# A change to a kernel

A Trainium2 kernel in Tile for eight cores. Each change is traced through the code before it is run; then its result is given, and at the end why.

## The inputs

From the reference program:

~~~python
kernel_name = 'mk_seq_postln_d1_jaxref_r4_a0f94d'
_drawn_inputs = setup_float32
def setup_float32(seed: int=0):
    np.random.seed(seed)
    _w = jnp.asarray
    def _L0_attn_setup():
        import math
        import jax, jax.numpy as jnp
        import numpy as np
        D = 256
        NH = 16
        DH = D // NH
        def _rope(q, k, base=10000.0):
            half = q.shape[-1] // 2
            freqs = jnp.arange(half, dtype=q.dtype) / half
            theta = 1.0 / base ** freqs
            t = jnp.arange(q.shape[-2], dtype=q.dtype)
            ang = t[:, None] * theta[None, :]
            cos = jnp.cos(ang)[None, None, :, :]
            sin = jnp.sin(ang)[None, None, :, :]
            def rot(x):
                x1, x2 = (x[..., :half], x[..., half:])
                return jnp.concatenate([x1 * cos - x2 * sin, x1 * sin + x2 * cos], axis=-1)
            return (rot(q), rot(k))
        key = jax.random.key(0)
        k1, k2, k3 = jax.random.split(key, 3)
        x = jax.random.normal(k1, (2, 512, D), dtype=jnp.float32)
        s = 1.0 / math.sqrt(D)
        W_qkv = jax.random.normal(k2, (D, 3 * D), dtype=jnp.float32) * s
        W_o = jax.random.normal(k3, (D, D), dtype=jnp.float32) * s
        return {'x': x, 'W_qkv': W_qkv, 'W_o': W_o}
    _L0_attn_in = _L0_attn_setup()
    def _L0_ffn_setup():
        import jax, jax.numpy as jnp
        import numpy as np
        IN_DIM = 256
        OUT_DIM = 256
        NUM_EXPERTS = 8
        TOP_K = 2
        key = jax.random.key(0)
        ks = jax.random.split(key, 5)
        s = 1.0 / np.sqrt(IN_DIM)
        x = jax.random.normal(ks[0], (4, 512, IN_DIM), dtype=jnp.float32)
        Wg = jax.random.uniform(ks[1], (IN_DIM, NUM_EXPERTS), jnp.float32, -s, s)
        bg = jnp.zeros((NUM_EXPERTS,), jnp.float32)
        We = jax.random.uniform(ks[2], (NUM_EXPERTS, OUT_DIM, IN_DIM), jnp.float32, -s, s)
        be = jax.random.uniform(ks[3], (NUM_EXPERTS, OUT_DIM), jnp.float32, -s, s)
        return {'x': x, 'Wg': Wg, 'bg': bg, 'We': We, 'be': be}
    _L0_ffn_in = _L0_ffn_setup()
    _d = {'L0_attn_x': _L0_attn_in['x'], 'L0_attn_W_qkv': _L0_attn_in['W_qkv'], 'L0_attn_W_o': _L0_attn_in['W_o'], 'L0_ffn_Wg': _L0_ffn_in['Wg'], 'L0_ffn_bg': _L0_ffn_in['bg'], 'L0_ffn_We': _L0_ffn_in['We'], 'L0_ffn_be': _L0_ffn_in['be']}
    _x0 = _d['L0_attn_x']
    _d['L0_attn_x'] = jax.random.normal(jax.random.fold_in(jax.random.key(0), 1), (16, 1024, 256), dtype=_x0.dtype)
    del _x0
    return _d
def setup_float32(seed=0):
    import zlib
    import numpy as np
    out = dict(_drawn_inputs(seed))
    spreads = {'L0_ffn_bg': (0.0, 0.1)}
    factors = {}
    for name, (base, spread) in spreads.items():
        noise = np.random.default_rng([zlib.crc32(name.encode()), seed]).standard_normal(out[name].shape)
        drawn = base * np.exp(spread * noise) if base else spread * noise
        out[name] = jnp.asarray(drawn.astype(out[name].dtype))
    for name, factor in factors.items():
        out[name] = (out[name] * factor).astype(out[name].dtype)
    return out
def setup_inputs():
    return {k: jnp.asarray(v).astype(jnp.bfloat16) for k, v in setup_float32(0).items()}
~~~

## The kernel

This version passes the check below.

~~~python
import numpy as np
import ml_dtypes
import concourse.bass as bass
import concourse.tile as tile
from concourse import mybir
from concourse.mybir import ActivationFunctionType as AF
from concourse.mybir import AluOpType as ALU
BF = mybir.dt.bfloat16
F32 = mybir.dt.float32
NB, T, D, NH, NE = 2, 1024, 256, 16, 8
LO, HI = 1e-30, 1e20
NT = T // 128
ET = mybir.EngineType
ORDERED = {ET.PE, ET.DVE, ET.Activation, ET.Pool, ET.SP}
def input_shard_spec():
    return {"L0_attn_x": (("core_a", "core_b", "hbm"), None, None)}
def _const_table():
    p = np.arange(128)
    d = p % 16
    theta = 1.0 / (10000.0 ** ((d // 2) / 8.0))
    ang = np.arange(T)[None, :] * theta[:, None]
    cos = np.cos(ang)
    sin = np.where(d % 2 == 0, -1.0, 1.0)[:, None] * np.sin(ang)
    ident = np.eye(128)
    small = ident
    even = ((p // 16) % 2 == 0).astype(np.float64)
    msk = np.stack([even, 1.0 - even], axis=1)
    return (
        np.concatenate([small, msk], axis=1).astype(ml_dtypes.bfloat16),
        np.concatenate([cos, sin], axis=1).astype(ml_dtypes.bfloat16),
    )
def kernel(tc, ins, outs):
    nc = tc.nc
    x_in, wqkv_in, wo_in = ins["L0_attn_x"], ins["L0_attn_W_qkv"], ins["L0_attn_W_o"]
    wg_in, bg_in, we_in, be_in = ins["L0_ffn_Wg"], ins["L0_ffn_bg"], ins["L0_ffn_We"], ins["L0_ffn_be"]
    out = outs[0]
    small_np, cs_np = _const_table()
    small_d = nc.inline_tensor(small_np, name="small_consts")
    cs_d = nc.inline_tensor(cs_np, name="rope_consts")
    PSUM = bass.MemoryType.PSUM
    with (
        tc.tile_pool(name="const", bufs=1) as cp,
        tc.tile_pool(name="work", bufs=5) as wp,
        tc.tile_pool(name="probs", bufs=23) as pp,
        tc.tile_pool(name="dram", bufs=1, space=bass.MemoryType.DRAM) as dp,
        tc.tile_pool(name="ps_s", bufs=3, space=PSUM) as ps_s,
        tc.tile_pool(name="ps_m", bufs=2, space=PSUM) as ps_m,
    ):
        wqk = pp.tile([128, 2, 512], BF, tag="p", name="wqk")
        wvv = cp.tile([128, 2, 256], BF, name="wvv")
        wsw = pp.tile([128, 2, 512], BF, tag="p", name="wsw")
        wpm = cp.tile([128, 2, 512], BF, name="wpm")
        sm = cp.tile([128, 128 + 2], BF, name="sm")
        cs = cp.tile([128, 2, T], BF, name="cs")
        wox = cp.tile([128, 2, 264], BF, name="wox")
        wo = wox[:, :, 0:256]
        wg = cp.tile([128, 2, NE], BF, name="wg")
        be = cp.tile([NE, D], BF, name="be")
        bgr = cp.tile([1, NE], BF, name="bgr")
        weT = cp.tile([128, 2, NE, D], BF, name="weT")
        xv = [x_in[b].rearrange("(t p) d -> p t d", p=128) for b in range(NB)]
        xs = [cp.tile([128, NT, 264], BF, name=f"x{b}") for b in range(NB)]
        for b in range(NB):
            nc.gpsimd.memset(xs[b][:, :, 256:264], 0.0)
        we_nat = [pp.tile([128, 2, 2, D], BF, tag="p", name="we") for _ in range(4)]
        nc.sync.dma_start(out=xs[0][:, 0:2, 0:256], in_=xv[0][:, 0:2, :])
        nc.scalar.dma_start(out=wqk[:], in_=wqkv_in[:, 0:512].rearrange("(k p) o -> p k o", p=128))
        nc.scalar.dma_start(out=wvv[:], in_=wqkv_in[:, 512:768].rearrange("(k p) o -> p k o", p=128))
        nc.sync.dma_start(out=sm[:], in_=small_d[:, :])
        csv = cs_d[:, :].rearrange("p (c t) -> p c t", c=2)
        nc.scalar.dma_start(out=cs[:, :, 0:256], in_=csv[:, :, 0:256])
        nc.scalar.dma_start(out=cs[:, :, 256:T], in_=csv[:, :, 256:T])
        for c in range(1, 4):
            nc.sync.dma_start(out=xs[0][:, 2 * c : 2 * c + 2, 0:256], in_=xv[0][:, 2 * c : 2 * c + 2, :])
        nc.sync.dma_start(out=wo, in_=wo_in[:, :].rearrange("(k p) o -> p k o", p=128))
        nc.sync.dma_start(out=wg[:], in_=wg_in[:, :].rearrange("(k p) e -> p k e", p=128))
        nc.sync.dma_start(out=be[:], in_=be_in[:, :])
        nc.sync.dma_start(out=bgr[:], in_=bg_in[:].unsqueeze(0))
        wev = we_in[:, :, :].rearrange("e (c p) i -> p e c i", p=128)
        for i in range(4):
            nc.sync.dma_start(out=we_nat[i][:], in_=wev[:, 2 * i : 2 * i + 2, :, :])
        for c in range(4):
            nc.sync.dma_start(out=xs[1][:, 2 * c : 2 * c + 2, 0:256], in_=xv[1][:, 2 * c : 2 * c + 2, :])
        ident = sm[:, 0:128]
        mskb = sm[:, 128:130]
        msk = cp.tile([128, 2], F32, name="msk")
        neg1 = cp.tile([128, 128], BF, name="neg1")
        warm = cp.tile([128, 1], F32, name="warm")
        mhalf = cp.tile([128, 1], F32, name="mhalf")
        gs = cp.tile([128, 2, NE], F32, name="gs")
        nc.gpsimd.memset(neg1[:], -1.0)
        nc.gpsimd.memset(mhalf[:], -0.5)
        nc.vector.memset(warm[:], 0.0)
        nc.scalar.activation(warm[:], warm[:], AF.Exp)
        xT = [cp.tile([128, 2, T], BF, name=f"xT{b}") for b in range(NB)]
        qT = [cp.tile([128, 2, T], BF, name=f"qT{b}") for b in range(NB)]
        kM = [[cp.tile([128, 2, T], BF, name=f"k{m}{b}") for m in range(2)] for b in range(NB)]
        va = [cp.tile([128, NT, NH, 17], BF, name=f"va{b}") for b in range(NB)]
        for b in range(NB):
            nc.gpsimd.memset(va[b][:, :, :, 16:17], 1.0)
        rdx = cp.tile([128, NB * NT * NH + 2], F32, name="rden")
        rden = rdx[:, 0 : NB * NT * NH].rearrange("p (t h) -> p t h", h=NH)
        obufs = {}
        every = dp.tile([8, NB * NT, 128, D], BF, name="every")
        wv = wqk[:].rearrange("p k (h s d) -> p k h s d", s=2, d=8)
        pv = wpm[:].rearrange("p k (h d s) -> p k h d s", s=2, d=8)
        sv = wsw[:].rearrange("p k (h d s) -> p k h d s", s=2, d=8)
        for k in range(2):
            for i in range(2):
                nc.vector.tensor_copy(pv[:, k, :, :, i], wv[:, k, :, i, :])
                (nc.gpsimd if i else nc.vector).tensor_copy(sv[:, k, :, :, i], wv[:, k, :, 1 - i, :])
        nc.vector.tensor_copy(msk[:], mskb)
        LAT, DLAT, SAFE = 220.0, 130.0, 450.0
        clk = dict(pe=0.0, dve=0.0, pool=0.0, act=0.0)
        bank = [0.0, 0.0]
        INF = float("inf")
        ents = []
        running = []
        nest = [0]
        class Ent:
            def __init__(self, gen, prio, long=False):
                self.gen, self.prio, self.alive = gen, prio, True
                self.nxt = next(gen)
                ents.append(self)
        final = []
        def resume(e):
            running.append(e)
            try:
                e.nxt = next(e.gen)
            except StopIteration:
                e.alive = False
                ents.remove(e)
            running.remove(e)
        def fill_dve(until):
            if nest[0]:
                return
            nest[0] += 1
            while True:
                best = None
                for e in ents:
                    if e.nxt[0] == "dve" and e not in running:
                        st = max(clk["dve"], e.nxt[1])
                        if best is None or (st, e.prio()) < best[:2]:
                            best = (st, e.prio(), e)
                if tail[0] and best is not None:
                    for e in ents:
                        if e in final and e.nxt[0] == "dve" and e not in running and e.nxt[1] < best[0] + best[2].nxt[2]:
                            best = (max(clk["dve"], e.nxt[1]), 0, e)
                if best is None or best[0] + best[2].nxt[2] > until + 60:
                    break
                resume(best[2])
            nest[0] -= 1
        def dve(cost, after):
            fill_dve(after)
            clk["dve"] = max(clk["dve"], after) + cost
            return clk["dve"]
        def pool(cost, after):
            clk["pool"] = max(clk["pool"], after) + cost
            return clk["pool"]
        TICK, HOT, WANT = 3413.0, 3060.0, 1.15
        ticks = {-1: 0.0}
        lag = [0.0]
        def idle_to(t):
            if t > clk["pe"]:
                lag[0] += (t - clk["pe"]) * WANT
                clk["pe"] = t
        def pe(cost, cols=None):
            cols = 1.9 * cost if cols is None else cols
            n = int(clk["pe"] // TICK)
            took = cost if ticks.get(n - 1, 0.0) >= HOT else 1.6 * cost
            clk["pe"] += took
            n = int(clk["pe"] // TICK)
            ticks[n] = ticks.get(n, 0.0) + cols
            lag[0] = max(lag[0] + took * WANT - cols, -600.0)
            return clk["pe"]
        def mtile(shape, dtype, name):
            i = min(range(len(bank)), key=lambda n: bank[n])
            assert bank[i] < INF
            bank[i] = INF
            if i < 2:
                return ps_m.tile(shape, dtype, tag="m", name=name), i
            return ps_s.tile(shape, dtype, tag="s", name=name), i
        spare = [None, 0.0]
        def warm_mm(out, n):
            nc.tensor.matmul(out, lhsT=neg1[:], rhs=cs[:, 0, 0:n], start=True, stop=True, skip_group_check=True)
            lag[0] = min(lag[0], 2000.0)
            return pe(n / 1.93, n)
        def keep_warm(limit):
            if tail[0] or lag[0] < limit:
                return
            if spare[0] is not None and spare[1] <= clk["pe"]:
                warm_mm(spare[0][:, 0, :, :], 512)
            elif min(bank) <= clk["pe"]:
                w, i = mtile([128, 512], F32, "warmup")
                bank[i] = warm_mm(w[:], 512)
        def free(i, t):
            bank[i] = t + 300.0
        longs = [0]
        tail = [False]
        def qkv(b, c):
            early = b == 0 and c == 0
            double = b == 0 and c < 2
            eng = nc.vector if double else nc.gpsimd
            sl = slice(c * 256, (c + 1) * 256)
            seq = list(due)
            prior = seq[: max(0, seq.index((b, c)) - 1)] if (b, c) in seq else []
            yield "pe", 0.0, 270.0, True, False, lambda: not any(key in chunk and chunk[key].alive for key in prior)
            tp, bk = mtile([128, 2, 256], BF, "tp")
            for i in range(2):
                for k in range(2):
                    nc.tensor.transpose(tp[:, k, i * 128 : (i + 1) * 128], xs[b][:, 2 * c + i, k * 128 : (k + 1) * 128], ident)
            t = pe(270)
            if early:
                nc.scalar.copy(xT[b][:, :, sl], tp[:])
                t += 700
            else:
                nc.vector.tensor_copy(xT[b][:, :, sl], tp[:])
                t = dve(330, t + LAT)
            free(bk, t)
            tx = t + LAT
            kr = wp.tile([128, 2, 256], BF, tag="kr", name="kr", bufs=2)
            raws = []
            tk = [0.0, 0.0]
            for s in range(2):
                for h in range(2 if double else 1):
                    yield "pe", tx, 270.0, True
                    ps, bk = mtile([128, 2, 256], F32, "ab")
                    for v in range(2):
                        w, g = ((wpm, wsw)[v], h) if double else (wpm, v)
                        col = s * 256 + g * 128
                        if v:
                            yield "pe", 0.0, 270.0, False
                        for k in range(2):
                            nc.tensor.matmul(ps[:, v, :], lhsT=w[:, k, col : col + 128], rhs=xT[b][:, k, sl], start=k == 0, stop=k == 1)
                        t = pe(265)
                    if double:
                        tt = wp.tile([128, 2, 256], BF, tag="rt", name="rt", bufs=2)
                        t = dve(600, t + LAT)
                        nc.vector.tensor_tensor(out=tt[:], in0=ps[:], in1=cs[:, :, sl], op=ALU.mult)
                        free(bk, t)
                        dst = kr[:, h, :] if s else qT[b][:, h, sl]
                        eng.tensor_tensor(out=dst, in0=tt[:, 0, :], in1=tt[:, 1, :], op=ALU.add)
                        tk[s] = dve(200, t + DLAT)
                    else:
                        raw = wp.tile([128, 2, 256], BF, tag="raw", name="raw", bufs=4)
                        t = dve(600, t + LAT)
                        nc.vector.tensor_copy(raw[:], ps[:])
                        free(bk, t)
                        swp = wp.tile([128, 2, 256], BF, tag="swp", name="swp", bufs=4)
                        for i in range(2):
                            nc.sync.dma_start(out=swp[i::2], in_=raw[1 - i :: 2])
                        raws.append((raw, swp, t + 3500))
            yield "pe", tx, 270.0, True
            ps, bk = mtile([128, 2, 256], F32, "vp")
            for i in range(2):
                tt = 2 * c + i
                if i:
                    yield "pe", 0.0, 270.0, False
                for k in range(2):
                    nc.tensor.matmul(ps[:, i, :], lhsT=xT[b][:, k, tt * 128 : (tt + 1) * 128], rhs=wvv[:, k, :], start=k == 0, stop=k == 1)
                t = pe(265)
            if early:
                t += 900
            else:
                t = dve(600, t + LAT)
            (nc.scalar.copy if early else nc.vector.tensor_copy)(va[b][:, 2 * c : 2 * c + 2, :, 0:16], ps[:].rearrange("p i (h d) -> p i h d", d=16))
            free(bk, t)
            for s, (raw, swp, ts) in enumerate(raws):
                tt = wp.tile([128, 2, 2, 256], BF, tag="rt2", name="rt2", bufs=2)
                for v, src in ((0, raw), (1, swp)):
                    yield "dve", ts if v else 0.0, 335.0
                    t = dve(335, ts if v else 0.0)
                    nc.vector.tensor_tensor(out=tt[:, v], in0=src[:], in1=cs[:, v : v + 1, sl].to_broadcast([128, 2, 256]), op=ALU.mult)
                eng.tensor_tensor(out=kr[:] if s else qT[b][:, :, sl], in0=tt[:, 0], in1=tt[:, 1], op=ALU.add)
                tk[s] = pool(1105, t + LAT)
            for m in range(2):
                yield "dve", tk[1] + LAT, 265.0
                dve(265, tk[1] + LAT)
                nc.vector.tensor_scalar(out=kM[b][m][:, :, sl], in0=kr[:], scalar1=msk[:, m : m + 1], scalar2=None, op0=ALU.mult)
        def prep():
            for e in range(NE):
                yield "pe", 0.0, 270.0, True
                tp, bk = mtile([128, 2, 256], BF, "wt")
                for oc in range(2):
                    for k in range(2):
                        nc.tensor.transpose(tp[:, k, oc * 128 : (oc + 1) * 128], we_nat[e // 2][:, e % 2, oc, k * 128 : (k + 1) * 128], ident)
                t = dve(331, pe(270) + LAT)
                nc.vector.tensor_copy(weT[:, :, e, :], tp[:])
                free(bk, t)
        def prep_gate():
            woT = pp.tile([128, 2, 256], BF, tag="p", name="woT")
            yield "pe", 0.0, 270.0, True
            tp, bk = mtile([128, 2, 256], BF, "wt")
            for oc in range(2):
                for k in range(2):
                    nc.tensor.transpose(tp[:, oc, k * 128 : (k + 1) * 128], wo[:, k, oc * 128 : (oc + 1) * 128], ident)
            t = dve(331, pe(270) + LAT)
            nc.vector.tensor_copy(woT[:], tp[:])
            free(bk, t)
            yield "pe", t + SAFE, 200.0, True
            ps, bk = mtile([128, 4, NE], F32, "gp")
            for k in range(2):
                for oc in range(2):
                    nc.tensor.matmul(ps[:, k, :], lhsT=woT[:, oc, k * 128 : (k + 1) * 128], rhs=wg[:, oc, :], start=oc == 0, stop=oc == 1)
            for k in range(2):
                nc.tensor.matmul(ps[:, 2, :], lhsT=neg1[:], rhs=wg[:, k, :], start=k == 0, stop=k == 1)
            nc.tensor.matmul(ps[:, 3, :], lhsT=neg1[0:1, :], rhs=bgr[0:1, :], start=True, stop=True)
            t = dve(160, pe(200) + LAT)
            nc.vector.tensor_copy(wox[:, :, 256:264], ps[:, 0:2])
            nc.vector.tensor_copy(gs[:], ps[:, 2:4])
            free(bk, t)
        def pv_work(b, t, P, tr):
            n = max(1, 14 // (t + 1))
            order = [0, 1, 2, 3, 8, 9, 10, 11, 4, 5, 6, 7, 12, 13, 14, 15]
            cost = 17.0 * (t + 1)
            yield "pe", tr[0], cost * n, True, True
            pvb, bk = mtile([128, 512], F32, "pv")
            pv = pvb[:, 0 : NH * 17].rearrange("p (h d) -> p h d", d=17)
            longs[0] += 1
            for hi, h in enumerate(order):
                if hi and (hi % n == 0 or hi == 8):
                    if lag[0] > 300 and not tail[0]:
                        warm_mm(pvb[:, 272:512], 240)
                    yield "pe", tr[hi // 8], cost * n, False
                g, j, par = h // 8, (h % 8) // 2, h % 2
                for kb in range(t + 1):
                    nc.tensor.matmul(pv[:, h, :], lhsT=P[kb][j // 2][:, j % 2, g * 2 + par, :], rhs=va[b][:, kb, h, :], start=kb == 0, stop=kb == t)
                pe(cost, cost)
                if hi % 8 == 7:
                    held[0] -= t + 1
            pv_end(b, t, pv, bk)
            longs[0] -= 1
        def pv_end(b, t, pv, bk):
            bt = b * NT + t
            td = dve(165, clk["pe"] + LAT)
            nc.vector.reciprocal(rden[:, bt, :], pv[:, :, 16])
            ybf = wp.tile([128, NH, 16], BF, name="ybf")
            td = dve(335, td + DLAT)
            nc.vector.tensor_tensor(out=ybf[:], in0=pv[:, :, 0:16], in1=rden[:, bt, :].unsqueeze(2).to_broadcast([128, NH, 16]), op=ALU.mult)
            free(bk, td)
            normed[0] += 1
            if normed[0] == NB * NT - 1:
                Ent(guard_most(td), lambda: 9)
            if normed[0] == NB * NT:
                Ent(guard(td), lambda: 9)
            post_q.append((bt, post_work(b, t, ybf, td + SAFE)))
            admit()
        last = {}
        normed = [0]
        def guard_most(t):
            end = (NB * NT - 1) * NH
            for i, op in enumerate((ALU.max, ALU.min)):
                yield "dve", t, 310.0
                dve(310, t)
                nc.vector.tensor_reduce(out=rdx[:, end + NH + i : end + NH + i + 1], in_=rdx[:, 0:end], op=op, axis=mybir.AxisListType.X)
        def guard(t):
            end = (NB * NT - 1) * NH
            rv = rdx[:, end : end + NH + 2]
            ext = wp.tile([128, 2], F32, name="ext", bufs=1)
            yield "dve", t, 160.0
            nc.vector.tensor_reduce(out=ext[:, 0:1], in_=rv, op=ALU.max, axis=mybir.AxisListType.X)
            nc.vector.tensor_reduce(out=ext[:, 1:2], in_=rv, op=ALU.min, axis=mybir.AxisListType.X)
            t1 = dve(160, t)
            yield "dve", t1 + DLAT, 140.0
            nc.vector.tensor_scalar(out=ext[:, 0:1], in0=ext[:, 0:1], scalar1=HI, scalar2=None, op0=ALU.is_le)
            nc.vector.tensor_scalar(out=ext[:, 1:2], in0=ext[:, 1:2], scalar1=LO, scalar2=None, op0=ALU.is_ge)
            t1 = dve(140, t1 + DLAT)
            yield "dve", t1 + DLAT, 70.0
            t1 = dve(70, t1 + DLAT)
            nc.vector.tensor_tensor(out=oblast[:, D : D + 1], in0=ext[:, 0:1], in1=ext[:, 1:2], op=ALU.mult)
        def judge():
            good = wp.tile([128, 1], BF, name="good", bufs=1)
            nc.vector.tensor_reduce(out=good[:], in_=lastslot[:, :, D], op=ALU.min, axis=mybir.AxisListType.X)
            ps, bk = mtile([1, 1], F32, "flag")
            nc.tensor.matmul(ps[:], lhsT=good[:], rhs=neg1[:, 0:1], start=True, stop=True)
            nc.vector.tensor_copy(verdict[:], ps[:])
        def pv_last(b, t, P, kbs, tr):
            first, final = len(kbs) > 1, len(kbs) == 1
            for n, kb in enumerate(kbs):
                yield "pe", tr[kb], 275.0, first and n == 0, False, lambda: first or not last["ent"].alive
                if first and n == 0:
                    last["pv"], last["bk"] = mtile([128, NH, 17], F32, "pv")
                for h in range(NH):
                    g, j, par = h // 8, (h % 8) // 2, h % 2
                    nc.tensor.matmul(
                        last["pv"][:, h, :],
                        lhsT=P[kb][j // 2][:, j % 2, g * 2 + par, :],
                        rhs=va[b][:, kb, h, :],
                        start=first and n == 0 and h == 0,
                        stop=final,
                        skip_group_check=True,
                    )
                pe(275, 275)
            held[0] -= 2 * len(kbs)
            if final:
                pv_end(b, t, last["pv"], last["bk"])
        def post_work(b, t, ybf, tr):
            bt = b * NT + t
            yield "pe", tr, 140.0, True
            yf = ybf[:].rearrange("p h d -> p (h d)")
            tp, bk = mtile([128, 2, 128], BF, "yt")
            for k in range(2):
                nc.tensor.transpose(tp[:, k, :], yf[:, k * 128 : (k + 1) * 128], ident)
            yT = wp.tile([128, 2, 128], BF, name="yT")
            t1 = dve(200, pe(140) + LAT)
            nc.vector.tensor_copy(yT[:], tp[:])
            free(bk, t1)
            yield "pe", t1 + SAFE, 330.0, True
            r, bk = mtile([128, 264], F32, "r")
            tsl = slice(t * 128, (t + 1) * 128)
            for k in range(2):
                nc.tensor.matmul(r[:], lhsT=yT[:, k, :], rhs=wox[:, k, :], start=k == 0, stop=False, skip_group_check=True)
            for k in range(2):
                nc.tensor.matmul(r[:, 256:264], lhsT=xT[b][:, k, tsl], rhs=wg[:, k, :], start=False, stop=k == 1, skip_group_check=True)
            rb = wp.tile([128, 264], F32, name="rb")
            t1 = dve(340, pe(330) + LAT)
            nc.vector.tensor_tensor(out=rb[:], in0=r[:], in1=xs[b][:, t, :], op=ALU.add)
            free(bk, t1)
            st = wp.tile([128, 6], F32, name="st")
            mv = wp.tile([128, 2], F32, name="mv")
            rs = wp.tile([128, 1], F32, name="rs")
            yield "dve", t1 + DLAT, 335.0
            t1 = dve(335, t1 + DLAT)
            nc.vector.bn_stats(st[:], rb[:, 0:256])
            yield "dve", t1 + DLAT, 80.0
            t1 = dve(80, t1 + DLAT)
            nc.vector.bn_aggr(mv[:], st[:])
            yield "dve", t1 + DLAT, 70.0
            t1 = dve(70, t1 + DLAT)
            rstd(rs, mv)
            tr = pool(505, t1 + LAT)
            lg = wp.tile([128, NE], F32, name="lg")
            yield "dve", t1, 140.0
            dve(140, t1)
            nc.vector.scalar_tensor_tensor(out=lg[:], in0=gs[:, 0, :], scalar=mv[:, 0:1], in1=rb[:, 256:264], op0=ALU.mult, op1=ALU.add)
            yield "dve", tr + LAT, 140.0
            t1 = dve(140, tr + LAT)
            nc.vector.scalar_tensor_tensor(out=lg[:], in0=lg[:], scalar=rs[:], in1=gs[:, 1, :], op0=ALU.mult, op1=ALU.subtract)
            m8 = wp.tile([128, 8], F32, name="m8")
            yield "dve", t1 + DLAT, 80.0
            t1 = dve(80, t1 + DLAT)
            nc.vector.max(m8[:], lg[:])
            nm = wp.tile([128, 1], F32, name="nm")
            yield "dve", t1 + DLAT, 70.0
            t1 = dve(70, t1 + DLAT)
            nc.vector.tensor_scalar(out=nm[:], in0=m8[:, 0:1], scalar1=-1.0, scalar2=None, op0=ALU.mult)
            x1 = wp.tile([128, 256], BF, name="x1")
            yield "dve", tr + LAT, 325.0
            tx = dve(325, tr + LAT)
            nc.vector.tensor_scalar(out=x1[:], in0=rb[:, 0:256], scalar1=mv[:, 0:1], scalar2=rs[:], op0=ALU.subtract, op1=ALU.mult)
            ge = wp.tile([128, NE], F32, name="ge")
            yield "act", t1 + LAT, 195.0
            clk["act"] = max(clk["act"], t1 + LAT) + 195
            t1 = clk["act"]
            nc.scalar.activation(ge[:], lg[:], AF.Exp, bias=nm[:], scale=1.0)
            gsum = wp.tile([128, 1], F32, name="gsum")
            gw = wp.tile([128, NE], F32, name="gw")
            yield "dve", t1 + LAT, 140.0
            t1 = dve(140, t1 + LAT)
            nc.vector.scalar_tensor_tensor(out=gw[:], in0=lg[:], scalar=m8[:, 1:2], in1=ge[:], op0=ALU.is_ge, op1=ALU.mult, accum_out=gsum[:])
            yield "dve", t1 + DLAT, 75.0
            t1 = dve(75, t1 + DLAT)
            nc.vector.reciprocal(gsum[:], gsum[:])
            gb = wp.tile([128, NE], BF, name="gb")
            ac = wp.tile([128, 256], F32, name="ac")
            final_tile = bt == NB * NT - 1
            if final_tile:
                x1T = wp.tile([128, 2, 128], BF, name="x1T")
                yield "pe", tx + SAFE, 140.0, True
                x1p, bk = mtile([128, 2, 128], BF, "x1p")
                for k in range(2):
                    nc.tensor.transpose(x1p[:, k, :], x1[:, k * 128 : (k + 1) * 128], ident)
                tp = pe(140)
                t2 = dve(200, tp + LAT)
                nc.vector.tensor_copy(x1T[:], x1p[:])
                free(bk, t2)
                gf = wp.tile([128, NE], F32, name="gf", bufs=1)
                tg = dve(133, t1 + DLAT)
                nc.vector.tensor_scalar(out=gf[:], in0=gw[:], scalar1=gsum[:], scalar2=None, op0=ALU.mult)
                t1 = dve(133, t1)
                nc.vector.tensor_copy(gb[:], gf[:])
                gT = wp.tile([NE, 128], BF, name="gT")
                part = [(0, 0), (0, 1), (1, 0), (1, 1)]
                acx = [ac2t[:, i, :] for ac2t in [pp.tile([128, 2, 256], F32, tag="p", name="ac2") for _ in range(2)] for i in range(2)]
                ta = td = tg
                for n, e2 in enumerate((0, 3, 1, 2)):
                    yield "pe", t2 + SAFE, 530.0, True
                    yp, bk = mtile([128, 2, 256], F32, "yp")
                    for k in range(2):
                        nc.tensor.matmul(yp[:], lhsT=x1T[:, k, :], rhs=weT[:, k, 2 * e2 : 2 * e2 + 2, :], start=k == 0, stop=k == 1)
                    tp = pe(530) + LAT
                    for i in range(2):
                        e = 2 * e2 + i
                        if e >= 5:
                            nc.scalar.activation(acx[e - 5], yp[:, i, :], AF.Copy, scale=gf[:, e : e + 1])
                            ta = max(ta, tp) + 300
                            if e == 7:
                                nc.gpsimd.tensor_tensor(out=acx[1], in0=acx[1], in1=acx[2], op=ALU.add)
                        else:
                            td = dve(396, max(td, tp)) + DLAT
                            nc.vector.scalar_tensor_tensor(out=ac[:], in0=yp[:, i, :], scalar=gf[:, e : e + 1], in1=x1[:] if e == 0 else ac[:], op0=ALU.mult, op1=ALU.add)
                    if e2 == 2:
                        nc.gpsimd.tensor_tensor(out=acx[1], in0=acx[0], in1=acx[1], op=ALU.add)
                    free(bk, max(td, ta))
                    if n == 1:
                        yield "pe", t1 + SAFE, 70.0, True
                        gp, bk = mtile([NE, 128], BF, "gtp")
                        nc.tensor.transpose(gp[:], gb[:], ident)
                        nc.vector.tensor_copy(gT[:], gp[:])
                        tq = dve(131, pe(70) + LAT)
                        free(bk, tq)
                        yield "pe", tq + SAFE, 140.0, True
                        bp, bk = mtile([128, 256], F32, "yp")
                        nc.tensor.matmul(bp[:], lhsT=gT[:], rhs=be[:], start=True, stop=True)
                        nc.scalar.copy(acx[3], bp[:])
                        nc.gpsimd.tensor_tensor(out=acx[1], in0=acx[1], in1=acx[3], op=ALU.add)
                        ta = max(ta, pe(140) + LAT) + 300
                        free(bk, ta)
                t1 = dve(335, max(td, ta + 1000)) + DLAT
                nc.vector.tensor_tensor(out=ac[:], in0=ac[:], in1=acx[1], op=ALU.add)
            else:
                yield "dve", t1 + DLAT, 133.0
                t1 = dve(133, t1 + DLAT)
                nc.vector.tensor_scalar(out=gb[:], in0=gw[:], scalar1=gsum[:], scalar2=None, op0=ALU.mult)
                yield "pe", max(t1, tx) + SAFE, 210.0, True
                x1p, bk = mtile([128, 3, 128], BF, "x1p")
                nc.tensor.transpose(x1p[0:NE, 2, :], gb[:], ident)
                for k in range(2):
                    nc.tensor.transpose(x1p[:, k, :], x1[:, k * 128 : (k + 1) * 128], ident)
                gT = wp.tile([NE, 128], BF, name="gT")
                t1 = pe(210)
                t2 = dve(131, t1 + LAT)
                nc.vector.tensor_copy(gT[:], x1p[0:NE, 2, :])
                x1T = wp.tile([128, 2, 128], BF, name="x1T")
                t1 = dve(200, t1 + LAT)
                nc.vector.tensor_copy(x1T[:], x1p[:, 0:2, :])
                free(bk, t1)
                gd = dp.tile([NE, 128], BF, name=f"gd{bt}", tag=f"gd{bt}")
                nc.sync.dma_start(out=gd[:], in_=gT[:])
                G = wp.tile([128, NE, 128], BF, name="G", bufs=3)
                nc.sync.dma_start(out=G[:], in_=gd[:].unsqueeze(0).to_broadcast([128, NE, 128]))
                tg = t2 + 7000
                xg = wp.tile([128, NE, 2, 128], BF, name="xg", bufs=3)
                tsc = []
                for i in range(4):
                    on_pool = i == 3 and not tail[0]
                    if on_pool:
                        tsc.append(pool(1150, tg))
                    else:
                        yield "dve", tg, 335.0
                        tsc.append(dve(335, tg))
                    (nc.gpsimd if on_pool else nc.vector).tensor_tensor(
                        out=xg[:, 2 * i : 2 * i + 2],
                        in0=x1T[:].unsqueeze(1).to_broadcast([128, 2, 2, 128]),
                        in1=G[:, 2 * i : 2 * i + 2, :].unsqueeze(2).to_broadcast([128, 2, 2, 128]),
                        op=ALU.mult,
                    )
                yield "pe", max(tsc) + SAFE, 400.0, True, True, lambda: not prep_ent[0].alive
                yp, bk = mtile([128, 256], F32, "yp")
                longs[0] += 1
                nc.tensor.matmul(yp[:], lhsT=gT[:], rhs=be[:], start=True, stop=False, skip_group_check=True)
                pe(133)
                for e in range(NE):
                    if e:
                        yield "pe", 0.0, 265.0, False
                    for k in range(2):
                        nc.tensor.matmul(yp[:], lhsT=xg[:, e, k, :], rhs=weT[:, k, e, :], start=False, stop=e == NE - 1 and k == 1, skip_group_check=True)
                    t1 = pe(265)
                t1 = dve(331, t1 + LAT)
                nc.vector.tensor_tensor(out=ac[:], in0=yp[:], in1=x1[:], op=ALU.add)
                free(bk, t1)
                longs[0] -= 1
            st2 = wp.tile([128, 6], F32, name="st2")
            mv2 = wp.tile([128, 2], F32, name="mv2")
            rs2 = wp.tile([128, 1], F32, name="rs2")
            yield "dve", t1 + DLAT, 335.0
            t1 = dve(335, t1 + DLAT)
            nc.vector.bn_stats(st2[:], ac[:])
            yield "dve", t1 + DLAT, 75.0
            t1 = dve(75, t1 + DLAT)
            nc.vector.bn_aggr(mv2[:], st2[:])
            yield "dve", t1 + DLAT, 70.0
            t1 = dve(70, t1 + DLAT)
            rstd(rs2, mv2)
            t1 = pool(505, t1 + LAT)
            late = bt >= NB * NT - 4
            if late:
                yield "dve", t1 + LAT, 325.0
                dve(325, t1 + LAT)
            else:
                pool(1189, 0.0)
            (nc.vector if late else nc.gpsimd).tensor_scalar(out=out_slot(bt), in0=ac[:], scalar1=mv2[:, 0:1], scalar2=rs2[:], op0=ALU.subtract, op1=ALU.mult)
            done_tile(bt)
            inflight[0] -= 1
            admit()
        def rstd(dst, mv):
            nc.vector.tensor_scalar(out=dst[:], in0=mv[:, 1:2], scalar1=1e-5, scalar2=None, op0=ALU.add)
            nc.gpsimd.tensor_tensor(out=dst[:], in0=dst[:], in1=mhalf[:], op=ALU.pow)
        post_q = []
        inflight = [0]
        def admit():
            while post_q and inflight[0] < 5:
                bt, gen = post_q.pop(0)
                inflight[0] += 1
                e = Ent(gen, lambda bt=bt: 2 + bt * 0.01)
                if bt == NB * NT - 1:
                    final.append(e)
        groups = [(0, 2), (2, 4), (4, 6), (6, 8), (8, 10), (10, 12), (12, 13), (13, 14), (14, 15), (15, 16)]
        cc_box = []
        prep_ent = []
        stores = []
        left = {i: hi - lo for i, (lo, hi) in enumerate(groups)}
        ov = out[:, :, :].rearrange("(r b) (t p) d -> r (b t) p d", b=NB, p=128)
        oblast = cp.tile([128, D + 8], BF, name="oblast")
        lastslot = cp.tile([128, 8, D + 8], BF, name="lastslot")
        nc.gpsimd.memset(oblast[:, D : D + 8], 1.0)
        verdict = cp.tile([1, 1], mybir.dt.int32, name="verdict")
        again = dp.tile([8, NB * NT, 128, D], BF, name="again")
        lastbuf = cp.tile([128, 8, 7, D], BF, name="lastbuf")
        lv = out[:, :, :].rearrange("(r b) (t p) d -> p r (b t) d", b=NB, p=128)
        def one_store():
            if stores:
                t, h = stores.pop(0)
                rs = slice(4 * h, 4 * h + 4)
                if t == NB * NT - 1:
                    nc.sync.dma_start(out=lv[:, rs, t, :], in_=lastslot[:, rs, 0:D])
                elif t >= 8:
                    nc.sync.dma_start(out=lv[:, rs, t, :], in_=lastbuf[:, rs, t - 8, :])
                else:
                    nc.sync.dma_start(out=ov[rs, t], in_=every[rs, t])
        def out_slot(bt):
            if bt == NB * NT - 1:
                return oblast[:, 0:D]
            for i, (lo, hi) in enumerate(groups):
                if lo <= bt < hi:
                    if i not in obufs:
                        obufs[i] = wp.tile([128, 2, D], BF, tag="ob", name="ob", bufs=4)
                    return obufs[i][:, bt - lo, :]
        def done_tile(bt):
            for i, (lo, hi) in enumerate(groups):
                if lo <= bt < hi:
                    left[i] -= 1
                    if left[i] == 0:
                        cc = cc_box[0]
                        if hi == NB * NT:
                            dst = lastslot[:]
                            inc = cc.remote_dma_broadcast_einops(dst, oblast[:], remote_sem=cc.sems[i], repeat="R p f -> S p R f")
                        elif lo >= 8:
                            dst = lastbuf[:, :, lo - 8 : hi - 8, :]
                            inc = cc.remote_dma_broadcast_einops(dst, obufs.pop(i)[:, 0 : hi - lo, :], remote_sem=cc.sems[i], repeat="R p t f -> S p R t f")
                        else:
                            dst = every[:, lo:hi]
                            inc = cc.remote_dma_broadcast_einops(dst, obufs.pop(i)[:, 0 : hi - lo, :], remote_sem=cc.sems[i], repeat="R p t f -> S R t p f", exact_deps=True)
                        cc.wait_inc(cc.sems[i], inc, acquire=[dst])
                        stores.extend((t, h) for t in range(lo, hi) for h in range(2))
        def norm(dst, src):
            st = wp.tile([128, 6], F32, name="st")
            mv = wp.tile([128, 2], F32, name="mv")
            rs = wp.tile([128, 1], F32, name="rs")
            nc.vector.bn_stats(st[:], src)
            nc.vector.bn_aggr(mv[:], st[:])
            rstd(rs, mv)
            nc.vector.tensor_scalar(out=dst, in0=src, scalar1=mv[:, 0:1], scalar2=rs[:], op0=ALU.subtract, op1=ALU.mult)
            return mv, rs
        def mt(shape, dtype):
            return ps_m.tile(shape, dtype, tag="m", name="safe")
        def safe_tile(b, t, dst):
            n = (t + 1) * 128
            tsl = slice(t * 128, n)
            ybf = wp.tile([128, NH, 16], BF, name="ybf")
            for h in range(NH):
                g, j, par = h // 8, (h % 8) // 2, h % 2
                rows = slice(32 * j, 32 * j + 32)
                sp = ps_s.tile([128, T], F32, tag="s", name="safe_s")
                for lo in range(0, n, 512):
                    hi = min(n, lo + 512)
                    nc.tensor.matmul(sp[:, lo:hi], lhsT=qT[b][rows, g, tsl], rhs=kM[b][par][rows, g, lo:hi], start=True, stop=True)
                sc = wp.tile([128, T], F32, tag="xg", name="safe_sc", bufs=3)
                nc.vector.tensor_copy(sc[:, 0:n], sp[:, 0:n])
                nc.gpsimd.affine_select(out=sc[:, tsl], in_=sc[:, tsl], pattern=[[-1, 128]], compare_op=ALU.is_ge, fill=-3.0e38, base=0, channel_multiplier=1)
                mx = wp.tile([128, 2], F32, name="mx")
                nc.vector.tensor_reduce(out=mx[:, 0:1], in_=sc[:, 0:n], op=ALU.max, axis=mybir.AxisListType.X)
                nc.vector.tensor_scalar(out=sc[:, 0:n], in0=sc[:, 0:n], scalar1=mx[:, 0:1], scalar2=None, op0=ALU.subtract)
                pb = pp.tile([128, T], BF, tag="p", name="safe_p")
                nc.scalar.activation(pb[:, 0:n], sc[:, 0:n], AF.Exp, scale=0.25)
                yps = mt([128, 17], F32)
                pt = pp.tile([128, T], BF, tag="p", name="safe_pt")
                for kb in range(t + 1):
                    tp = mt([128, 128], BF)
                    nc.tensor.transpose(tp[:], pb[:, kb * 128 : kb * 128 + 128], ident)
                    nc.vector.tensor_copy(pt[:, kb * 128 : kb * 128 + 128], tp[:])
                for kb in range(t + 1):
                    nc.tensor.matmul(yps[:], lhsT=pt[:, kb * 128 : kb * 128 + 128], rhs=va[b][:, kb, h, :], start=kb == 0, stop=kb == t)
                nc.vector.reciprocal(mx[:, 1:2], yps[:, 16:17])
                nc.vector.tensor_scalar(out=ybf[:, h, :], in0=yps[:, 0:16], scalar1=mx[:, 1:2], scalar2=None, op0=ALU.mult)
            yf = ybf[:].rearrange("p h d -> p (h d)")
            tp = mt([128, 2, 128], BF)
            for k in range(2):
                nc.tensor.transpose(tp[:, k, :], yf[:, k * 128 : (k + 1) * 128], ident)
            yT = wp.tile([128, 2, 128], BF, name="yT")
            nc.vector.tensor_copy(yT[:], tp[:])
            r = mt([128, 264], F32)
            for k in range(2):
                nc.tensor.matmul(r[:], lhsT=yT[:, k, :], rhs=wox[:, k, :], start=k == 0, stop=False, skip_group_check=True)
            for k in range(2):
                nc.tensor.matmul(r[:, 256:264], lhsT=xT[b][:, k, tsl], rhs=wg[:, k, :], start=False, stop=k == 1, skip_group_check=True)
            rb = wp.tile([128, 264], F32, name="rb")
            nc.vector.tensor_tensor(out=rb[:], in0=r[:], in1=xs[b][:, t, :], op=ALU.add)
            x1 = wp.tile([128, 256], BF, name="x1")
            mv, rs = norm(x1[:], rb[:, 0:256])
            lg = wp.tile([128, NE], F32, name="lg")
            nc.vector.scalar_tensor_tensor(out=lg[:], in0=gs[:, 0, :], scalar=mv[:, 0:1], in1=rb[:, 256:264], op0=ALU.mult, op1=ALU.add)
            nc.vector.scalar_tensor_tensor(out=lg[:], in0=lg[:], scalar=rs[:], in1=gs[:, 1, :], op0=ALU.mult, op1=ALU.subtract)
            m8 = wp.tile([128, 8], F32, name="m8")
            nc.vector.max(m8[:], lg[:])
            nm = wp.tile([128, 1], F32, name="nm")
            nc.vector.tensor_scalar(out=nm[:], in0=m8[:, 0:1], scalar1=-1.0, scalar2=None, op0=ALU.mult)
            ge = wp.tile([128, NE], F32, name="ge")
            nc.scalar.activation(ge[:], lg[:], AF.Exp, bias=nm[:], scale=1.0)
            gsum = wp.tile([128, 1], F32, name="gsum")
            gw = wp.tile([128, NE], F32, name="gw")
            nc.vector.scalar_tensor_tensor(out=gw[:], in0=lg[:], scalar=m8[:, 1:2], in1=ge[:], op0=ALU.is_ge, op1=ALU.mult, accum_out=gsum[:])
            nc.vector.reciprocal(gsum[:], gsum[:])
            gf = wp.tile([128, NE], F32, name="gf", bufs=1)
            nc.vector.tensor_scalar(out=gf[:], in0=gw[:], scalar1=gsum[:], scalar2=None, op0=ALU.mult)
            gb = wp.tile([128, NE], BF, name="gb")
            nc.vector.tensor_copy(gb[:], gf[:])
            tp = mt([128, 3, 128], BF)
            nc.tensor.transpose(tp[0:NE, 2, :], gb[:], ident)
            for k in range(2):
                nc.tensor.transpose(tp[:, k, :], x1[:, k * 128 : (k + 1) * 128], ident)
            gT = wp.tile([NE, 128], BF, name="gT")
            nc.vector.tensor_copy(gT[:], tp[0:NE, 2, :])
            x1T = wp.tile([128, 2, 128], BF, name="x1T")
            nc.vector.tensor_copy(x1T[:], tp[:, 0:2, :])
            yp = mt([128, 256], F32)
            nc.tensor.matmul(yp[:], lhsT=gT[:], rhs=be[:], start=True, stop=True)
            ac = wp.tile([128, 256], F32, name="ac")
            nc.vector.tensor_tensor(out=ac[:], in0=yp[:], in1=x1[:], op=ALU.add)
            for e in range(NE):
                yp = mt([128, 256], F32)
                for k in range(2):
                    nc.tensor.matmul(yp[:], lhsT=x1T[:, k, :], rhs=weT[:, k, e, :], start=k == 0, stop=k == 1)
                nc.vector.scalar_tensor_tensor(out=ac[:], in0=yp[:], scalar=gf[:, e : e + 1], in1=ac[:], op0=ALU.mult, op1=ALU.add)
            norm(dst, ac[:])
        tiles = [(b, t) for b in range(NB) for t in range(NT)]
        units = [(b, t, kb) for b, t in tiles for kb in [t] + list(range(t))]
        due = {(b, t // 2): u for u, (b, t, kb) in reversed(list(enumerate(units))) if u}
        due = dict(sorted(((k, u) for k, u in due.items() if k != (0, 0)), key=lambda i: i[1]))
        selects = []
        held = [0]
        u_now = [0]
        def emit_select(force=False):
            while selects and (force or max(clk["pool"], selects[0][1]) + 1033 <= clk["pe"] + 1500):
                pt, ready, box, p = selects.pop(0)
                box[p] = max(box[p], pool(1033, ready) + LAT)
                nc.gpsimd.affine_select(out=pt[:], in_=pt[:], pattern=[[0, 8], [1, 128]], compare_op=ALU.is_ge, fill=0.0, base=0, channel_multiplier=-1)
        def start_of(e):
            t = max(clk["pe"], e.nxt[1])
            if e.nxt[3]:
                t = max(t, min(bank))
                if len(e.nxt) > 4 and e.nxt[4] and longs[0]:
                    t = INF
                if len(e.nxt) > 5 and not e.nxt[5]():
                    t = INF
            return t
        def rank(e):
            p = e.prio()
            if e is last.get("ent") or e in final:
                return -100
            if tail[0]:
                return -p if p >= 2 else p
            return p if e.nxt[3] else p - 10
        def pick(now):
            best = None
            for e in ents:
                if tail[0] and final and e is not final[0] and final[0].alive and final[0].nxt[0] == "pe" and now + 1.6 * e.nxt[2] > final[0].nxt[1]:
                    continue
                if e.nxt[0] == "pe" and e not in running and start_of(e) <= now + 40:
                    if best is None or rank(e) < rank(best):
                        best = e
            return best
        def fill_pe(earliest, latest):
            while True:
                fill_dve(clk["pe"])
                emit_select()
                keep_warm(1200)
                e = pick(clk["pe"])
                if e is None:
                    if clk["pe"] >= earliest:
                        return
                    idle_to(min(clk["pe"] + 60, max(earliest, clk["pe"] + 1)))
                    keep_warm(200)
                    continue
                if clk["pe"] + e.nxt[2] > latest + 150 and clk["pe"] >= earliest and held[0] < 20:
                    return
                resume(e)
        def finish(e):
            while e.alive:
                if e.nxt[0] == "pe":
                    t = start_of(e)
                    if t == INF:
                        fill_pe(clk["pe"] + 100, clk["pe"] + 600)
                        continue
                    idle_to(t)
                fill_dve(clk["pe"])
                if e.alive:
                    resume(e)
        def act_stages():
            for e in list(ents):
                if e.nxt[0] == "act" and e.nxt[1] <= clk["act"] + 20:
                    resume(e)
        with tc.collective(replica_groups=[list(range(8))], shared_outs=[every[:], lastbuf[:], lastslot[:], again[:]], sems=len(groups) + 4) as cc, tc.manual_schedule(engines=ORDERED):
            cc_box.append(cc)
            chunk = {}
            first = Ent(qkv(0, 0), lambda: 0)
            finish(first)
            gate = Ent(prep_gate(), lambda: 1.3)
            lead = {(0, 1): 99, (0, 2): 8, (0, 3): 9, (1, 0): 14, (1, 1): 10, (1, 2): 8, (1, 3): 8}
            n = 0
            for key in due:
                if key == (0, 3):
                    prep_ent.append(Ent(prep(), lambda: 1.2 if u_now[0] > 5 else 4))
                chunk[key] = Ent(qkv(*key), lambda key=key, n=n: (1 if due[key] - u_now[0] <= lead[key] else 5) + n * 0.01)
                n += 1
            slot = [0.0, 0.0, 0.0]
            nslot = 0
            Ps = {}
            Pr = {}
            Kt = {}
            for u, (b, t, kb) in enumerate(units):
                u_now[0] = u
                if u % 2 == 0 or len(stores) > 6:
                    one_store()
                if u == 4:
                    finish(gate)
                if (b, t // 2) in chunk and kb == t and t % 2 == 0:
                    finish(chunk[(b, t // 2)])
                a, c = nslot % 3, (nslot + 1) % 3
                nslot += 2
                earliest = max(slot[a], slot[c])
                st = [ps_s.tile([128, 2, 4, 128], F32, tag="s", name="s") for _ in range(2)]
                spare[:] = [st[0], slot[a]]
                fill_pe(earliest, clk["act"] - 480 - LAT)
                idle_to(earliest)
                spare[0] = None
                for gi in range(4):
                    g, par = gi // 2, gi % 2
                    for j in range(4):
                        rows = slice(32 * j, 32 * j + 32)
                        nc.tensor.matmul(
                            st[j // 2][:, j % 2, gi, :],
                            lhsT=kM[b][par][rows, g, kb * 128 : (kb + 1) * 128],
                            rhs=qT[b][rows, g, t * 128 : (t + 1) * 128],
                            start=True,
                            stop=True,
                        )
                ts = pe(480, 512) + LAT
                box = Pr.setdefault((b, t), [0.0, 0.0])
                P = []
                for p in range(2):
                    act_stages()
                    pt = pp.tile([128, 2, 4, 128], BF, tag="p", name="p")
                    clk["act"] = max(clk["act"], ts) + 904
                    nc.scalar.activation(pt[:], st[p][:], AF.Exp, scale=0.25)
                    slot[(a, c)[p]] = clk["act"] + LAT
                    box[p] = max(box[p], clk["act"] + LAT)
                    if kb == t:
                        selects.append((pt, clk["act"] + LAT, box, p))
                    P.append(pt)
                    Kt.setdefault((b, t), {})[kb] = clk["act"] + LAT
                held[0] += 2
                Ps.setdefault((b, t), {})[kb] = P
                if b == NB - 1 and t == NT - 1:
                    if kb >= t - 2 and kb < t:
                        emit_select(force=True)
                        kbs = [t] + list(range(t - 1)) if kb == t - 2 else [t - 1]
                        Kt[b, t][t] = max(box)
                        e = Ent(pv_last(b, t, Ps[b, t], kbs, Kt[b, t]), lambda kb=kb: 1 + kb * 0.01)
                        last.setdefault("parts", []).append(e)
                        last.setdefault("ent", e)
                elif (kb == t - 1) or t == 0:
                    emit_select(force=True)
                    Ent(pv_work(b, t, Ps.pop((b, t)), box), lambda u=u: 1.5 + u * 0.001)
            bank.extend(slot)
            tail[0] = True
            for e in list(last["parts"]):
                finish(e)
            umodel = dict(clk)
            while ents:
                act = [e for e in ents if e.nxt[0] == "act"]
                for e in act:
                    if e.nxt[1] <= max(clk["pe"], clk["act"]):
                        resume(e)
                fill_pe(clk["pe"] + 60, INF)
            while stores:
                one_store()
            judge()
            count = nc.values_load(verdict[0:1, 0:1], min_val=-128, max_val=0)
            with tc.If(count > -128):
                for q in range(4):
                    ob = pp.tile([128, 4, D], BF, tag="p", name="ob2")
                    for i in range(4):
                        safe_tile((4 * q + i) // NT, (4 * q + i) % NT, ob[:, i, :])
                    sem = cc.sems[len(groups) + q]
                    sl = slice(4 * q, 4 * q + 4)
                    inc = cc.remote_dma_broadcast_einops(again[:, sl], ob[:], remote_sem=sem, repeat="R p t f -> S R t p f", exact_deps=True)
                    cc.wait_inc(sem, inc, acquire=[again[:, sl]])
                    for t in range(4 * q, 4 * q + 4):
                        nc.sync.dma_start(out=ov[:, t], in_=again[:, t])
~~~

## The check

Each version is built for the chip and then run in the instruction-level simulator with its race detector on. The run must end, and the outputs must be finite and agree with the reference within bounds. A version can fail by a data race, a semaphore race, a deadlock, NaN or inf, wrong values, a read of memory that it has not written, or a refusal by the build. The simulator fills memory that was never written with NaN and refuses most reads of bytes that still belong to an earlier tile. Tile gives a tile its slot at its first write; tiles of one tag take their slots in the order in which the code first writes them, while other ready work may be reordered; a deadlock over slots is found when the kernel is built. The race detector takes semaphore waits and drains, with what follows from them, as order. Queue order serves between TensorE's matmuls and transposes, except in the row-tile case below; on another engine it does not order a compute instruction's write after an earlier compute instruction's read, whatever the distance. It also counts as data races, when nothing orders them, two engines on one PSUM bank and 32-partition quadrant, reads included; two matmuls from different row tiles of one tiling mode into one bank and quadrant; and two Pool instructions in which different Q7 cores both read or both write the same 16 partitions, the cores being counted from each operand's start partition. A wait on an engine's compute instruction covers its earlier compute instructions. Most reads of SBUF or PSUM bytes last written under another tensor's name are refused, padding included.

## Change 1, to the kernel above

~~~diff
--- before.py
+++ after.py
@@ -743,7 +743,7 @@
                     nc.tensor.matmul(yp[:], lhsT=x1T[:, k, :], rhs=weT[:, k, e, :], start=k == 0, stop=k == 1)
                 nc.vector.scalar_tensor_tensor(out=ac[:], in0=yp[:], scalar=gf[:, e : e + 1], in1=ac[:], op0=ALU.mult, op1=ALU.add)
             norm(dst, ac[:])
-        tiles = [(b, t) for b in range(NB) for t in range(NT)]
+        tiles = [(0, 0), (0, 1), (0, 2), (0, 3), (1, 0), (0, 4), (1, 1), (0, 5), (1, 2), (0, 6), (1, 3), (1, 4), (1, 5), (0, 7), (1, 6), (1, 7)]
         units = [(b, t, kb) for b, t in tiles for kb in [t] + list(range(t))]
         due = {(b, t // 2): u for u, (b, t, kb) in reversed(list(enumerate(units))) if u}
         due = dict(sorted(((k, u) for k, u in due.items() if k != (0, 0)), key=lambda i: i[1]))
~~~

### Trace

1. The diff has one hunk. `tiles` changes from batch-major order to an interleaved literal list. It moves `units`, `due`, the order of score units, the chunk order, the order of `pv_work`/`post_work`, and so the demand on tags "p", "ob", "ybf", "G", "xg" and the broadcast groups. No shape, bank declaration, tag, semaphore count or access pattern is edited.

2. Is the list a permutation? Batch 0 has t = 0,1,2,3,4,5,6,7 and batch 1 has t = 0,1,2,3,4,5,6,7, each once. Units total 2 × 36 = 72. The last tile is still (1,7), which `if b == NB - 1 and t == NT - 1` needs.

3. `due` by hand. Tile starts are (0,0) 0, (0,1) 1, (0,2) 3, (0,3) 6, (1,0) 10, (0,4) 11, (1,1) 16, (0,5) 18, (1,2) 24, (0,6) 27, (1,3) 34, (1,4) 38, (1,5) 43, (0,7) 49, (1,6) 57, (1,7) 64. The dict sorts to (0,1):3, (1,0):10, (0,2):11, (1,1):24, (0,3):27, (1,2):38, (1,3):57. Every key has an entry in `lead`.

4. Can a unit read qT, kM or va before its chunk writes them? `finish(chunk[(b, t // 2)])` fires only at even t with `kb == t`. The even tile comes first in each pair, as with (0,6) at 27 before (0,7) at 49. Keys kb ≤ t lie in earlier chunks: (1,4) needs chunks (1,0), (1,1), (1,2), finished at 10, 24, 38. No unwritten read arises here.

5. Can `finish` hang on its own gate? `prior` is `seq[: max(0, index - 1)]`. For (0,2), index 2, it is [(0,1)], finished at u=3. For (0,3), index 4, it is the first three keys, all finished by u=11. The forced order equals `seq`, so the gate opens. Two chunks may overlap, needing four `raw`, four `swp` and two `kr`, equal to their bufs.

6. `key == (0, 3)` still occurs once, so `prep_ent` holds one entity, created in the same loop before any unit.

7. Groups. Normalisation order in bt is roughly 0,1,2,3,8,4,9,5,10,6,11,12,13,7,14,15. Do open pairs exhaust `tag="ob"` with `bufs=4`? In that order (8,10) and (4,6) are open together, then (10,12) and (6,8); later (6,8) remains open while 12 and 13 each open and close. At most two are open at once. Priority `2 + bt * 0.01` and `inflight[0] < 5` can perturb this, but deadlock needs four half-filled groups and then a fifth write; 9 and 5 would have to lag behind 12.

8. Destinations: bt < 8 goes to `every[:, lo:hi]`, 8 to 14 to `lastbuf`, 15 to `lastslot`; `one_store` splits at 8 the same way. `cc.sems[i]` is per group, waited once. Completion out of index order shares nothing between groups.

9. Guard: `normed[0] == NB * NT - 1` makes `guard_most` read `rdx[:, 0:240]`, so all tiles but (1,7) must be normalised first. Pending (1,6) holds 14 probability tiles; adding those of (1,7) passes `held[0] < 20`, and `fill_pe` then keeps resuming work that can start. (1,6) should be drained well before `pv_last` ends.

10. Slots of tag "p": 23, with four `we_nat` and `wsw` live early. Now (1,0) and (0,2) both have priority 1 before u=11, ahead of `pv_work` at 1.5, and `prep` is 1.2 from u=6. If no PV ran, u=9 would need 20 P tiles plus 4 = 24. But PE spare time from u=3 is about 7 × 1300 ns; the two chunks cost about 3700, `prep` 2160 and the first three PVs about 1630, and the chunks stall on `tx`, which lets PV start. The build should find no cycle, though the margin is thinner.

11. Could a fourth `xg` (bufs=3) precede prep's DVE copies, while its slot waits on expert matmuls gated by `not prep_ent[0].alive`? The fourth tile's PV comes after u=9 and `tg = t2 + 7000` adds several units. Prep, above every post stage, should end first. `ybf` (bufs=5) sees a smoother arrival than before: the old order started tiles 8 to 12 between u=36 and 46.

12. xs[1] now feeds PE by u=10 instead of 36. Its DMAs are issued before the loop, and Tile waits on their semaphores, so this can cost only time.

13. Race and value faults have no new source: each tile's operands and accumulation groups are unchanged. The riskiest change is slot pressure in "p" before u=11, held by `held[0] < 20` and the PE slack. The forecast is a pass, with a slot deadlock as the main alternative.

Verdict before the run: it passes the check (chance of passing: 73 in 100).

### Result

The version deadlocked.

~~~text
concourse.bass_interp.DeadlockException: Deadlock detected!
Tile ybf_1219 (needed by I-1220, InstTensorTensor from kernel.py::339) is waiting for a slot of tag 'ybf' (without tag= or offset=, a tile's tag is its name) of pool 'work' (bufs=5); all of that tag's slots are held by ybf_1056, ybf_1076, ybf_720, ybf_841, ybf_964.
Tile ab_1254 (needed by I-1255, InstMatmult from kernel.py::234) is waiting for a slot of tag 'm' of pool 'ps_m' (bufs=2); all of that tag's slots are held by ab_1221, pv_1109.
If the tiles on a line above must be live at the same time, raise bufs= for their tag or give some of them another tag.
Core 0, ins I-1227, InstTensorCopy from kernel.py::247 deadlocked waiting for instruction I-1220, InstTensorTensor from kernel.py::339 to start in instruction I-1227
Core 0, ins I-1229, InstDMACopy from kernel.py::251 deadlocked waiting for instruction I-1227, InstTensorCopy from kernel.py::247 to complete in instruction I-1229
Core 0, ins I-1230, InstDMACopy from kernel.py::251 deadlocked waiting for instruction I-1227, InstTensorCopy from kernel.py::247 to complete in instruction I-1230
Core 0, ins I-1230, InstDMACopy from kernel.py::251 deadlocked waiting for instruction I-1229, InstDMACopy from kernel.py::251 to start in instruction I-1230
Core 0, ins I-1256, InstMatmult from kernel.py::234 deadlocked waiting for instruction I-1255, InstMatmult from kernel.py::234 to start in instruction I-1256
Core 0, ins I-1257, InstMatmult from kernel.py::234 deadlocked waiting for instruction I-1256, InstMatmult from kernel.py::234 to start in instruction I-1257
Core 0, ins I-1260, InstTensorScalarPtr from kernel.py::279 deadlocked waiting for instruction I-1227, InstTensorCopy from kernel.py::247 to start in instruction I-1260
Core 0, ins I-1261, InstTensorCopy from kernel.py::247 deadlocked waiting for instruction I-1258,
~~~

## Trying a fix

Step 11 met tag 'ybf' but expected smoother arrival. I-1220 is the DVE normalisation writing ybf_1219. All five slots are held, and pv_1109 and ab_1221 fill tag 'm'. PE stops at I-1255 on ab_1254; ab_1221's copy I-1227 stands behind I-1220. So the transposes that would free the five ybf tiles lie later in PE order. They belong to `post_work`, at priority 2, while chunks rank 1, `prep` 1.2 and PV 1.5. The new `tiles` order puts chunks (1,0), (0,2), (1,1) and six PVs, likely up to (0,4), into units 1 to 17. The repair must bound untransposed ybf tiles and lift their transposes. More slots hardly fit: the code's tiles total about 212,400 of about 212,800 bytes per partition. `xg` has the same slip: three slots, five posts in flight, reads also at priority 2. It gets a gate too.

~~~diff
--- before.py
+++ after.py
@@ -314,5 +314,5 @@
             order = [0, 1, 2, 3, 8, 9, 10, 11, 4, 5, 6, 7, 12, 13, 14, 15]
             cost = 17.0 * (t + 1)
-            yield "pe", tr[0], cost * n, True, True
+            yield "pe", tr[0], cost * n, True, True, lambda: len(fresh) < 5
             pvb, bk = mtile([128, 512], F32, "pv")
             pv = pvb[:, 0 : NH * 17].rearrange("p (h d) -> p h d", d=17)
@@ -340,4 +340,5 @@
             free(bk, td)
             normed[0] += 1
+            fresh.add(bt)
             if normed[0] == NB * NT - 1:
                 Ent(guard_most(td), lambda: 9)
@@ -403,4 +404,5 @@
                 nc.tensor.transpose(tp[:, k, :], yf[:, k * 128 : (k + 1) * 128], ident)
             yT = wp.tile([128, 2, 128], BF, name="yT")
+            fresh.discard(bt)
             t1 = dve(200, pe(140) + LAT)
             nc.vector.tensor_copy(yT[:], tp[:])
@@ -523,5 +525,6 @@
                 t1 = dve(133, t1 + DLAT)
                 nc.vector.tensor_scalar(out=gb[:], in0=gw[:], scalar1=gsum[:], scalar2=None, op0=ALU.mult)
-                yield "pe", max(t1, tx) + SAFE, 210.0, True
+                yield "pe", max(t1, tx) + SAFE, 210.0, True, False, lambda: gated[0] < 3
+                gated[0] += 1
                 x1p, bk = mtile([128, 3, 128], BF, "x1p")
                 nc.tensor.transpose(x1p[0:NE, 2, :], gb[:], ident)
@@ -567,4 +570,5 @@
                         nc.tensor.matmul(yp[:], lhsT=xg[:, e, k, :], rhs=weT[:, k, e, :], start=False, stop=e == NE - 1 and k == 1, skip_group_check=True)
                     t1 = pe(265)
+                gated[0] -= 1
                 t1 = dve(331, t1 + LAT)
                 nc.vector.tensor_tensor(out=ac[:], in0=yp[:], in1=x1[:], op=ALU.add)
@@ -598,4 +602,6 @@
             nc.gpsimd.tensor_tensor(out=dst[:], in0=dst[:], in1=mhalf[:], op=ALU.pow)
         post_q = []
+        fresh = set()
+        gated = [0]
         inflight = [0]
         def admit():
@@ -603,5 +609,5 @@
                 bt, gen = post_q.pop(0)
                 inflight[0] += 1
-                e = Ent(gen, lambda bt=bt: 2 + bt * 0.01)
+                e = Ent(gen, lambda bt=bt: (0.5 if len(fresh) > 2 and bt in fresh and not tail[0] else 2) + bt * 0.01)
                 if bt == NB * NT - 1:
                     final.append(e)
~~~

From three waiting ybf tiles on, their transposes outrank chunks, and no ordinary PV starts with five waiting, so the sixth write has a reader already emitted. yT and later tiles stay within five through `inflight`; xg and G stay within three. No bytes are added. The risk is a postponed PV holding probability tiles until tag "p" runs out of 23, or open pairs exhausting "ob". The extra early PE work is only 140 ns of modelled cost per tile, so a pass is more likely. Chance of passing: 70 in 100.

The patched version passed the check.

The pass confirms that the version patched in three places no longer deadlocks; it was not run on a chip. The patch cures the `ybf` fault and keeps `tiles`. A PV may wait, and a fourth tile's `x1p` transposes wait while three tiles are between those transposes and their last expert matmul. "their transposes outrank chunks" holds only where `pick` compares a chunk's step that takes a new bank: `rank` subtracts 10 from steps that continue in an open bank, and `finish` resumes a chunk without asking `pick`. The bound on unread `ybf` tiles before `pv_last` is therefore the gate in `pv_work`. The transpose lift, the `pv_work` gate and the `xg` gate are not proven singly. `pv_last` still has no such gate. "only 140 ns" holds when warm; otherwise `pe` charges `1.6 * cost`, 224.

## Why change 1 failed

The deciding rule comes from the check and the message: slots of a tag go to first writes in code order, and an engine held to a fixed order cannot reach a releasing read that stands behind work waiting, directly or not, for the blocked write. In the first kernel no count capped the unread `ybf` tiles. That kernel passed, so the spacing of its work, by inference, closed no such cycle: the third later chunk was due at u=21 and the sixth tile's scores ended at u=20, where the change has u=11 and u=15.

On a chip. The build stops while the instructions are being ordered, so no program exists and nothing reaches a chip.

The trace in hindsight. Step 11 rested on "`ybf` (bufs=5) sees a smoother arrival than before". It counted tiles 8 to 12 of the old order (u=36 to 46, correct) but never the new front, where (1,0) and (0,4) follow (0,3) directly.

It also never asked when `ybf` slots are released. The printed `rank` and the allocation in `pv_end` before `admit()` were enough to ask whether PV and chunk work may outrun the transposes.

Step 10 saw the same priority contest with the two chunks (1,0) and (0,2), but charged it only to tag "p", and closed with "The build should find no cycle" on rough time sums. Those left out that `finish` resumes whatever is left of a chunk directly, at u=10 and again at u=11.

Step 13 therefore named the wrong slot tag; its alternative, a slot deadlock, was right only in kind. Steps 2 to 4 recount correctly. The patched version keeps the whole list of step 2 and passes, so the interleaving itself was sound once the transposes were lifted and the gates added.

To carry over. When a work order is permuted in a kernel with manually ordered engines, recount for each small slot tag how many tiles can be written before the last read of any one of them is issued, above all where that read has a low priority. An admission limit applied after the write does not bound that count.
